# A change to a kernel

A Trainium2 kernel in raw Bass. Each change is traced through the code before it is run; then its result is given, and at the end why.

## The inputs

From the reference program:

~~~python
kernel_name = 'mk_decoder_postln_d1_seqx_r4_871be3'
~~~

The reference program's inputs, by name, type and shape:

~~~text
x: float32 [4, 1024, 256]
ctx_1024: float32 [4, 154, 256]
L0_attn_Wq: float32 [16, 256, 64]
L0_attn_Wk: float32 [16, 256, 64]
L0_attn_Wv: float32 [16, 256, 64]
L0_attn_Wp: float32 [1024, 256]
L0_attn_bp: float32 [256]
L0_xattn_conv_w: float32 [4, 256, 256]
L0_xattn_conv_b: float32 [256]
L0_ffn_Wg: float32 [256, 8]
L0_ffn_W1: float32 [8, 256, 1024]
L0_ffn_W2: float32 [8, 1024, 256]
~~~

## The kernel

This version passes the check below. Parts that the changes do not touch are left out, as marked.

~~~python
import concourse.bass as bass
from concourse import mybir
from contextlib import ExitStack
F32 = mybir.dt.float32
F32R = mybir.dt.float32r
ACT = mybir.ActivationFunctionType
ALU = mybir.AluOpType
AX = mybir.AxisListType
P = 128
BANK = 512
HILO = 2
QK_BITES = 4
# ... lines 13 to 20 left out
def wait(eng, sem, value):
    if isinstance(value, int) and value <= 0:
        return
    eng.wait_ge(sem, value)
# ... lines 25 to 28 left out
def build_constants(nc, ctx):
    ident = ctx.enter_context(nc.sbuf_tensor("ident", [P, P], F32))
    ident_zeroed = ctx.enter_context(nc.semaphore("ident_zeroed"))
    ident_ready = ctx.enter_context(nc.semaphore("ident_ready"))
    passed = ctx.enter_context(nc.semaphore("passed"))
    return ident, ident_zeroed, ident_ready, passed
def build_attention(nc, x, xT_parts, Wq, Wk, Wv, o_dram, const, xT, qk_hi, qk_lo, early):
    B, _, _, KC, N = xT_parts.shape
    H, D, E = Wq.shape
    TILES = N // P
    HP = TILES
    CH = BANK // P
    PAIR_T = 2 * TILES
    IT_T = 2 * PAIR_T
    ITS = B * H // 4
# ... lines 44 to 48 left out
    T_PAIRS = TILES // 2
    GROUPS = B * T_PAIRS
    ASM = 12
    assert 2 * E == P and HP == 8 and SCALE == 0.125
    ident, ident_zeroed, ident_ready, _ = const
    FIRST_WORK = [("x^T", g) for g in range(T_PAIRS)] + [("bite", k) for k in range(QK_BITES)]
    rest = iter(range(T_PAIRS, GROUPS))
    FIRST_WORK += [("x^T", next(rest)) for _ in range(T_PAIRS)]
    for k in range(V_BITES):
        FIRST_WORK.append(("bite", QK_BITES + k))
        FIRST_WORK += [("x^T", next(rest)) for _ in range((GROUPS - 2 * T_PAIRS) // V_BITES)]
    with ExitStack() as ctx:
        def sb(name, shape, dt=F32):
            return ctx.enter_context(nc.sbuf_tensor(name, shape, dt))
        def sem(name):
            return ctx.enter_context(nc.semaphore(name))
        w_raw = sb("w_raw", [P, 2, KC, 2 * E])
        w_hi = sb("w_hi", [P, 2, KC, 2 * E], F32R)
        w_lo = sb("w_lo", [P, 2, KC, 2 * E], F32R)
        wv_raw = sb("wv_raw", [P, KC, 4 * E])
        wv_hi = sb("wv_hi", [P, KC, 4 * E], F32R)
        wv_lo = sb("wv_lo", [P, KC, 4 * E], F32R)
# ... lines 71 to 79 left out
        o_out = sb("o_out", [P, 2, TILES, 2 * E])
# ... lines 81 to 83 left out
        scores = [ctx.enter_context(nc.psum_tensor(f"scores{i}", [P, N], F32)) for i in range(2)]
        pT_ps = [ctx.enter_context(nc.psum_tensor(f"pT_ps{i}", [P, CH, P], F32)) for i in range(2)]
        av_ps = ctx.enter_context(nc.psum_tensor("av_ps", [P, BANK], F32))
        misc_ps = ctx.enter_context(nc.psum_tensor("misc_ps", [P, BANK], F32))
        x_tok = [buf.rearrange("p (t d) -> p t d", d=D)
                 for buf in (probs[:, :, :].rearrange("p a n -> p (a n)"),
                             o_out[:, :, :, :].rearrange("p a t e -> p (a t e)"))]
        def xT_place(b):
# ... lines 92 to 95 left out
            both = (pT_lo[:, b - 1].rearrange("p m n -> p (m n)")
                    .rearrange("p (a k n) -> p a k n", a=HILO, k=KC))
            return both[:, 0], both[:, 1]
        FIRST_BANKS = (misc_ps, av_ps)
        xT_ps = [bank[:, 0:BANK].rearrange("p (k n) -> p k n", k=KC) for bank in scores]
        x_in = [sem(f"x_in{b}") for b in range(B)]
# ... lines 102 to 104 left out
        xT_stored = [sem(f"xT_stored{b}") for b in range(B)]
# ... lines 106 to 145 left out
        def bites_before(it, pair, u):
            return bites_to(pair, it) + (V_BITES if pair == 0 else 0) + sum(x < u for x in BITE_SLOTS[pair])
        def v_view(bank):
            return bank[:, :].rearrange("p (m a h e) -> p a m h e", m=2, a=2, h=2)
# ... lines 150 to 153 left out
        def _(sp):
            def load_w(g, head):
                wait_then(sp, w_split, g, const[3])
                for i, w in enumerate((Wq, Wk)):
                    for k in range(KC):
# ... lines 159 to 161 left out
            def load_wv(it, head):
                wait_then(sp, wv_split, it, const[3])
                for k in range(KC):
# ... lines 165 to 222 left out
            def load_x(b):
                wait(sp, x_transposed, T_PAIRS * (b - 1))
                sp.dma_start(x_tok[b % 2], x[b].rearrange("(t p) d -> p t d", p=P)).then_inc(x_in[b], 16)
            load_x(0)
            load_w(0, 0)
            load_wv(0, 0)
            load_x(1)
            load_w(1, 2)
            load_x(2)
# ... lines 232 to 235 left out
            load_x(3)
            for b in (1, 2, 3, 0):
                store_xT(b)
            for b in range(B):
# ... lines 240 to 250 left out
            early.load_o(sp, 0)
            early.load_o(sp, 1)
            store_o(PAIRS - 1, 1, B - 1, H - 2)
            sp.wait_ge(o_stored, 16 * PAIRS)
        @block.gpsimd
        def _(pool):
# ... lines 257 to 274 left out
            pool.memset(ident[:, :], 0.0).then_inc(ident_zeroed, 1)
            pool.wait_ge(ident_zeroed, 1)
            pool.affine_select(out=ident[:, :], in_=ident[:, :], compare_op=ALU.not_equal, fill=1.0,
# ... lines 278 to 286 left out
        def _(pe):
# ... lines 288 to 290 left out
            def bite(g, k, of_it, bank):
                if k < QK_BITES:
# ... lines 293 to 295 left out
                    for n, (w, part) in enumerate(((w_hi, 0), (w_lo, 0), (w_hi, 1))):
                        for kc in range(KC):
                            last = pe.matmul(bank[:, :], w[:, i, kc, :], xT[:, part, kc, cols],
                                             start=(n == 0 and kc == 0), stop=(n == 2 and kc == KC - 1))
                else:
                    wait(pe, wv_split, of_it + 1)
                    for m in range(2):
                        mt = 2 * (k - QK_BITES) + m
                        for n, (w, part) in enumerate(((wv_hi, 0), (wv_lo, 0), (wv_hi, 1))):
                            for kc in range(KC):
                                last = pe.matmul(bank[:, m * 4 * E:(m + 1) * 4 * E],
                                                 xT[:, part, kc, mt * P:(mt + 1) * P], w[:, kc, :],
                                                 start=(n == 0 and kc == 0), stop=(n == 2 and kc == KC - 1))
                last.then_inc(bite_ready, 1)
            def score(it, tt):
                T = it * IT_T + tt
                pair, u = divmod(tt, PAIR_T)
                h, j = divmod(u, TILES)
# ... lines 314 to 318 left out
                for c in range(N // BANK):
                    cols = slice(c * BANK, (c + 1) * BANK)
                    pe.matmul(scores[tt % 2][:, cols], q, k_hh[:, par, h, cols], start=True, stop=False)
                    last = pe.matmul(scores[tt % 2][:, cols], q, k_ll[:, par, h, cols], start=False, stop=True)
                last.then_inc(scores_ready, 1)
            def slot(it, tt):
# ... lines 325 to 329 left out
                if exists(it, tt):
                    wait(pe, probs_ready, T + 1)
                    for half in range(2):
                        wait(pe, pT_lo_done, 2 * T + half - 1)
                        for m in range(CH):
                            mt = half * CH + m
                            last = pe.transpose(pT_ps[half][:, m, :], probs[:, tt % 2, mt * P:(mt + 1) * P],
                                                ident[:, :])
                        last.then_inc(pT_ready, 1)
                if (not first or tt >= CH) and exists(it, tt, -CH):
# ... lines 340 to 350 left out
                    for mt in (2 * part, 2 * part + 1):
                        v = v_st[:, 2 * vpar, mt, h].rearrange("p a e -> p (a e)")
                        pe.matmul(av_ps[:, :], v, pT_hi[:, cpar, mt, :], start=(mt == 0), stop=False)
                        last = pe.matmul(av_ps[:, :], v, pT_lo[:, cpar, mt, :], start=False, stop=(mt == HP - 1))
                    if part == CH - 1:
                        last.then_inc(av_ready, 1)
# ... lines 357 to 362 left out
                if tt % CH == 0 and (not first or tt >= 2 * CH) and exists(it, tt, -2 * CH):
# ... lines 364 to 370 left out
                    for m in range(CH):
                        last = pe.transpose(misc_ps[:, m * P:(m + 1) * P],
                                            oT[:, (tt // CH) % 2, m * P:(m + 1) * P], ident[:, :])
                    last.then_inc(fold_ready, 1)
            pe.wait_ge(ident_ready, 1)
            for kind, n in FIRST_WORK:
# ... lines 377 to 380 left out
                else:
# ... lines 382 to 384 left out
                    for t in range(2):
                        for k in range(KC):
                            last = pe.transpose(xT_ps[n % 2][:, k, t * P:(t + 1) * P],
                                                x_tok[b % 2][:, 2 * i + t, k * P:(k + 1) * P], ident[:, :])
                    last.then_inc(x_transposed, 1)
# ... lines 390 to 394 left out
        def _(act):
            def bite_hi(g, k, of_it, before, bank):
                wait(act, bite_ready, before + 1)
                if k < QK_BITES:
                    i, c = divmod(k, 2)
                    wait(act, qk_laid, 16 * ASM * g)
                    act.activation(qk_hi[:, i, c * BANK:(c + 1) * BANK], bank[:, :], ACT.Copy,
                                   scale=SCALE if i == 0 else 1.0).then_inc(bite_hi_done, 1)
                else:
                    wait(act, av_ready, 8 * of_it - 4)
                    wait(act, v_moved, 16 * of_it)
                    act.activation(v_part(k, 0), v_view(bank), ACT.Copy).then_inc(bite_hi_done, 1)
# ... lines 407 to 413 left out
            def slot(it, tt):
# ... lines 415 to 420 left out
                if tt % CH == 0 and (not first or tt >= 2 * CH) and exists(it, tt, -2 * CH):
# ... lines 422 to 424 left out
                    act.activation(oT[:, (tt // CH) % 2, :], av_ps[:, :], ACT.Copy).then_inc(oT_done, 1)
# ... lines 426 to 430 left out
                if exists(it, tt):
# ... lines 432 to 434 left out
                    for half in range(2):
                        wait(act, pT_ready, 2 * T + half + 1)
                        act.activation(pT_hi[:, (tt // CH) % 2, half * CH:(half + 1) * CH,
                                             (tt % CH) * P:(tt % CH + 1) * P],
                                       pT_ps[half][:, :, :], ACT.Copy).then_inc(pT_hi_done, 1)
            for kind, n in FIRST_WORK:
                if kind == "bite":
                    bite_hi(0, n, 0, n, FIRST_BANKS[n % 2])
                else:
                    b, i = divmod(n, T_PAIRS)
                    act.wait_ge(x_transposed, n + 1)
                    act.activation(xT_place(b)[0][:, :, i * 2 * P:(i + 1) * 2 * P], xT_ps[n % 2], ACT.Copy
# ... lines 447 to 450 left out
        def _(dve):
            def bite_lo(k, before, bank):
                wait(dve, bite_hi_done, before + 1)
                if k < QK_BITES:
                    i, c = divmod(k, 2)
                    cols = slice(c * BANK, (c + 1) * BANK)
                    dve.scalar_tensor_tensor(out=qk_lo[:, i, cols], in0=bank[:, :],
                                             scalar=SCALE if i == 0 else 1.0, in1=qk_hi[:, i, cols].bitcast(F32),
                                             op0=ALU.mult, op1=ALU.subtract).then_inc(bite_lo_done, 1)
                else:
                    dve.tensor_tensor(v_part(k, 1), v_view(bank), v_part(k, 0).bitcast(F32), ALU.subtract
# ... lines 462 to 467 left out
            def slot(it, tt):
# ... lines 469 to 474 left out
                if tt % CH == 1 and (not first or tt >= 2 * CH) and exists(it, tt, -2 * CH - 1):
# ... lines 476 to 483 left out
                    dve.tensor_reduce(o_sum[:, :, :], misc_ps[:, :].rearrange("p (m a e) -> p m e a", m=CH, a=2),
                                      AX.X, ALU.add).then_inc(fold_read, 1)
# ... lines 486 to 489 left out
                    dve.tensor_tensor(o_out[:, fpair, half * CH:(half + 1) * CH, h * E:(h + 1) * E],
                                      o_sum[:, :, :], inv_sum[:, :].rearrange("p (m a) -> p m a", a=1)
                                      .broadcast_to([P, CH, E]), ALU.mult).then_inc(o_done, 1)
# ... lines 493 to 515 left out
class ForProjection:
    RING = 3
    TILES = 2
    def __init__(self, nc, ctx, xT, qk_hi, qk_lo, o_dram, Wp):
        HE, D = Wp.shape
        CC = HE // P
# ... lines 522 to 527 left out
        self.o_tok = [qk_lo[:, i].bitcast(F32) for i in range(self.TILES)]
# ... lines 529 to 535 left out
    def load_o(self, sp, s):
        sp.dma_start(self.o_tok[s % self.RING], self.o_rows[s * P:(s + 1) * P, :]).then_inc(self.o_in[s % self.RING], 16)
    def split_wp_high(self, act):
        act.wait_ge(self.wp_in, 32)
        act.activation(self.wp_hi, self.wp_raw, ACT.Copy).then_inc(self.wp_hi_done, 1)
# ... lines 541 to 543 left out
class ExpertWeights:
    def __init__(self, nc, ctx, W1, W2):
        _, D, HID = W1.shape
        self.W1, self.W2 = W1, W2
        shapes = ([P, D // P, HID], [P, HID // P, D])
# ... lines 549 to 554 left out
    def load(self, sp, i, e):
        W = (self.W1, self.W2)[i]
        sp.dma_start(self.raw[i][:, :, :], W[e].rearrange("(k p) n -> p k n", p=P)).then_inc(self.loaded[i], 16)
    def split_high(self, act, i, e):
        act.wait_ge(self.loaded[i], 16 * (e + 1))
        act.activation(self.high[i][:, :, :], self.raw[i][:, :, :], ACT.Copy).then_inc(self.high_done[i], 1)
    def split_low(self, pool, i, e):
        pool.wait_ge(self.high_done[i], e + 1)
        pool.tensor_tensor(self.low[i][:, :, :], self.raw[i][:, :, :], self.high[i][:, :, :].bitcast(F32),
                           ALU.subtract).then_inc(self.split[i], 1)
def build_project_route(nc, o_dram, x, bp, ctx_in, conv_w, conv_b, Wg, x2, xe_dram, early, weights, const):
    B, N, D = x.shape
    HE = o_dram.shape[2]
    CC = HE // P
    S = ctx_in.shape[1]
    RATE = conv_w.shape[0]
    TILES = B * N // P
    TB = N // P
    HALF = N // 2
    TC = (S - RATE) // RATE + 1
    KC = D // P
    EX = Wg.shape[1]
    CAP = N // EX
    HT = HALF // P
    CT, CP = divmod(HALF - TC, P)
    MT, MP = divmod(N - S, P)
    SC = S - P * (TB - 1 - MT)
# ... lines 582 to 590 stand in the diff
    with ExitStack() as ctx:
        def sb(name, shape, dt=F32):
            return ctx.enter_context(nc.sbuf_tensor(name, shape, dt))
        def psum(name, shape):
            return ctx.enter_context(nc.psum_tensor(name, shape, F32))
        def sem(name):
            return ctx.enter_context(nc.semaphore(name))
        wp_hi, wp_lo, wp_split, o_in = early.wp_hi, early.wp_lo, early.wp_split, early.o_in
        bp_all = sb("bp_all", [P, D])
        eps = sb("eps", [P, 1])
        o_tok = early.o_tok + [sb("o_tok", [P, HE])[:, :]]
        oT_hi = sb("oT_hi", [P, LAG + 1, CC, P], F32R)
        oT_lo = sb("oT_lo", [P, LAG + 1, CC, P], F32R)
        x1 = sb("x1", [P, TILES, D])
        stats = sb("stats1", [P, 2, 6])
        moments = sb("moments1", [P, 2, 2])
        root = sb("root1", [P, 2])
        scale = sb("scale1", [P, 2])
# ... lines 609 to 615 stand in the diff
        scale2 = sb("scale2", [P, TB])
        before = sb("before", [P, P])
        ones = sb("ones", [P, P])
        rank = sb("rank", [P, EX])
        lower = sb("lower", [P, EX, EX])
        base = sb("base", [P, B, EX])
        logits = sb("logits", [P, TB, EX])
        top = sb("top", [P, TB])
        gates = sb("gates", [P, TB, EX])
# ... lines 625 to 640 left out
        inside = sb("inside", [P, TB, EX])
        kept = sb("kept", [P, TB, EX])
        row = sb("row", [P, TB])
        send_to = sb("send_to", [P, TILES], mybir.dt.uint32)
        oT_ps = [psum(f"oT_ps{i}", [P, CC, P]) for i in range(2)]
# ... lines 646 to 653 stand in the diff
        consts_set = sem("consts_set")
        x_in = [sem(f"x1_x_in{b}") for b in range(B)]
        xb_done = sem("xb_done")
        oT_ready = sem("oT_ready")
        oT_hi_done = sem("oT_hi_done")
        oT_lo_done = sem("oT_lo_done")
# ... lines 660 to 666 left out
        weights_in = sem("weights_in")
        moved = [sem(f"moved{b}") for b in range(B)]
        new_in = [sem(f"new_in{b}") for b in range(B)]
        old_cleared = sem("old_cleared")
        old_ready = sem("old_ready")
# ... lines 672 to 677 stand in the diff
        root2_done = sem("root2_done")
        x2_done = sem("x2_done")
        x2T_ready = sem("x2T_ready")
        x2T_done = sem("x2T_done")
        logits_ready = sem("logits_ready")
# ... lines 683 to 689 left out
        sent = sem("sent")
        block = ctx.enter_context(nc.Block())
        x1_b = x1[:, :, :].rearrange("p (b t) d -> p b t d", b=B)
        x2_b = x2[:, :, 0:D].rearrange("p (b t) d -> p b t d", b=B)
        MOVES = 4
# ... lines 695 to 726 stand in the diff
                                         ((slice(0, P - SM), HT, TB - 1), (slice(SM, P), HT + 1)),
                                         ((slice(P - SM, P), HT, TB - 2), (slice(0, SM), HT + 2))):
                            n = dst[2] - dst[1]
                            sp.dma_start(x2_b[dst[0], b, dst[1]:dst[2], :], x1_b[src[0], b, src[1]:src[1] + n, :]
                                         ).then_inc(moved[b], 16)
        @block.gpsimd
        def _(pool):
            pool.memset(eps[:, :], 1e-5).then_inc(consts_set, 1)
            pool.memset(ones[:, :], 1.0).then_inc(consts_set, 1)
            pool.wait_ge(bp_in, 16)
            bias = bp_all[:, :].rearrange("p (a d) -> p a d", a=1).broadcast_to([P, TB, D])
            for b in range(B):
                pool.wait_ge(x_in[b], 16)
                pool.tensor_tensor(x1_b[:, b], x1_b[:, b], bias, ALU.add).then_inc(xb_done, 1)
                if b == 0:
                    pool.memset(old_T[:, :, :, :], 0.0).then_inc(old_cleared, 1)
                    pool.iota(rank[:, :], pattern=[[-1, EX]], base=EX, channel_multiplier=0,
                              allow_small_or_imprecise_dtypes=True).then_inc(consts_set, 1)
                    pool.iota(base[:, :, :], pattern=[[CAP, B], [B * CAP, EX]], base=0, channel_multiplier=0,
                              allow_small_or_imprecise_dtypes=True).then_inc(consts_set, 1)
                    pool.iota(x2[:, :, ID:ID + 1].bitcast(mybir.dt.uint32), pattern=[[P, TILES]], base=0,
                              channel_multiplier=1).then_inc(consts_set, 1)
# ... lines 749 to 752 left out
                    pool.affine_select(out=lower[:, :, :],
                                       in_=ones[:, 0:EX * EX].rearrange("p (e f) -> p e f", e=EX),
                                       compare_op=ALU.is_gt, fill=0.0, base=0, pattern=[[1, EX], [-1, EX]],
                                       channel_multiplier=0).then_inc(consts_set, 1)
# ... lines 757 to 815 stand in the diff
                    pe.matmul(logits_ps, ones[:, :], tiles_before[:, 0:TB, :], start=False, stop=True)
                    pe.matmul(total_ps, ones[:, :], tiles_before[:, TB, :], start=True,
                              stop=True).then_inc(count_ready, 1)
            for s in range(SLOTS):
                if s < TILES:
                    pe.wait_ge(o_in[s % RING], 16 * (s // RING + 1))
                    wait(pe, oT_lo_done, s - 1)
                    for c in range(CC):
# ... lines 824 to 831 stand in the diff
                        pe.wait_ge(wp_split, 1)
                    ring = tile % (LAG + 1)
                    pe.wait_ge(oT_lo_done, tile + 1)
                    wait(pe, z_done, tile - 1)
                    for n, (a, w) in enumerate(((oT_hi, wp_hi), (oT_hi, wp_lo), (oT_lo, wp_hi))):
                        for c in range(CC):
# ... lines 838 to 859 stand in the diff
                if s < TILES:
# ... lines 861 to 871 stand in the diff
                    act.wait_ge(moments_done, tile + 1)
                    act.activation(root[:, par:par + 1], moments[:, par, 1:2], ACT.Sqrt,
                                   bias=eps[:, :]).then_inc(root_done, 1)
        @block.vector
        def _(dve):
# ... lines 877 to 881 left out
            def spread(a):
                return a[:, :].rearrange("p (t a) -> p t a", a=1).broadcast_to([P, TB, EX])
            def over_tokens(a):
                return a[:, :].rearrange("p (a e) -> p a e", a=1).broadcast_to([P, TB, EX])
            def place_old(b):
                dve.wait_ge(old_ready, b + 1)
                dve.wait_ge(old_cleared, 1)
# ... lines 889 to 905 stand in the diff
                dve.wait_ge(stats2_done, TB * (b + 1))
                for t in range(TB):
                    dve.bn_aggr(moments2[:, t, :], stats2[:, t, :]).then_inc(moments2_done, 1)
            def norm(b):
                dve.wait_ge(root2_done, b + 1)
                step(dve.reciprocal(scale2[:, :], root2[:, :]))
                for t in range(TB):
# ... lines 913 to 919 stand in the diff
                step(dve.tensor_reduce(top[:, :], gates[:, :, :], AX.X, ALU.add))
                step(dve.reciprocal(inv[:, :], top[:, :]))
                step(dve.tensor_tensor(gates[:, :, :], gates[:, :, :], spread(inv), ALU.mult))
                step(dve.tensor_reduce(gate[:, :], gates[:, :, :], AX.X, ALU.max))
                step(dve.tensor_tensor(work[:, :, :], gates[:, :, :], spread(gate), ALU.is_ge))
                dve.wait_ge(consts_set, CONSTS)
                step(dve.tensor_tensor(work[:, :, :], work[:, :, :], over_tokens(rank), ALU.mult))
                step(dve.tensor_reduce(first[:, :], work[:, :, :], AX.X, ALU.max))
                step(dve.tensor_tensor(mask[:, :, :], over_tokens(rank), spread(first), ALU.is_equal))
                step(dve.memset(tiles_before[:, 0, :], 0.0))
                for t in range(1, TB + 1):
                    ins = dve.tensor_tensor(tiles_before[:, t, :], tiles_before[:, t - 1, :], mask[:, t - 1, :],
                                            ALU.add)
                    if t < TB:
                        step(ins)
                ins.then_inc(mask_done, 1)
            def find_rows(b):
                tiles = slice(b * TB, (b + 1) * TB)
                base_b = base[:, b, :].rearrange("p (a e) -> p a e", a=1).broadcast_to([P, TB, EX])
                dve.wait_ge(count_ready, b + 1)
                dve.tensor_scalar(taken[:, :], total_ps, float(CAP), None, ALU.min)
                dve.tensor_scalar(dropped[:, :, :], logits_ps, -float(CAP), 0.0, ALU.add, ALU.max)
                dve.tensor_tensor(number[:, :, :], logits_ps, base_b, ALU.add)
                step(dve.scalar_tensor_tensor(out=kept[:, :, :], in0=logits_ps, scalar=float(CAP),
                                              in1=mask[:, :, :], op0=ALU.is_lt, op1=ALU.mult))
                dve.sem_inc(count_read, 1)
                dve.tensor_scalar(spare[:, :], taken[:, :], -1.0, float(CAP), ALU.mult, ALU.add)
                dve.tensor_tensor(spare_row[:, :], taken[:, :], base[:, b, :], ALU.add)
                dve.tensor_reduce(dropped_before[:, :], dropped[:, :, :], AX.X, ALU.add)
                dve.tensor_reduce(keep[:, :], kept[:, :, :], AX.X, ALU.add)
                step(dve.tensor_tensor(work[:, :, :], number[:, :, :], kept[:, :, :], ALU.mult))
                dve.tensor_reduce(row[:, :], work[:, :, :], AX.X, ALU.add)
                dve.tensor_tensor(x2[:, tiles, GATE:GATE + 1], gate[:, :].rearrange("p (t a) -> p t a", a=1),
                                  keep[:, :].rearrange("p (t a) -> p t a", a=1), ALU.mult)
                step(dve.tensor_tensor(triangle[:, :, :], lower[:, :, :],
                                       spare[:, :].rearrange("p (a f) -> p a f", a=1).broadcast_to([P, EX, EX]),
                                       ALU.mult))
                step(dve.tensor_reduce(spare_before[:, :], triangle[:, :, :], AX.X, ALU.add))
# ... lines 958 to 960 left out
                step(dve.tensor_tensor(work[:, :, :], number[:, :, :], over_tokens(spare_row), ALU.add))
                step(dve.scalar_tensor_tensor(out=inside[:, :, :], in0=number[:, :, :], scalar=0.0,
                                              in1=inside[:, :, :], op0=ALU.is_ge, op1=ALU.mult))
                step(dve.tensor_tensor(work[:, :, :], work[:, :, :], inside[:, :, :], ALU.mult))
                step(dve.tensor_reduce(place[:, :], work[:, :, :], AX.X, ALU.add))
                step(dve.tensor_scalar(keep[:, :], keep[:, :], -1.0, 1.0, ALU.mult, ALU.add))
# ... lines 967 to 975 stand in the diff
                    ring = s % (LAG + 1)
                    dve.tensor_tensor(oT_lo[:, ring], oT_ps[s % 2][:, :, :], oT_hi[:, ring].bitcast(F32),
                                      ALU.subtract).then_inc(oT_lo_done, 1)
                tile = s - LAG - 1
                if 0 <= tile < TILES:
                    par = tile % 2
                    dve.wait_ge(root_done, tile + 1)
                    dve.reciprocal(scale[:, par:par + 1], root[:, par:par + 1]).then_inc(scale_done, 1)
# ... lines 984 to 998 stand in the diff
                    dve.wait_ge(y_ready, tile + 1)
                    dve.wait_ge(xb_done, tile // TB + 1)
                    dve.tensor_tensor(x1[:, tile, :], y_ps[par][:, :], x1[:, tile, :], ALU.add).then_inc(z_done, 1)
                    dve.wait_ge(z_done, tile + 1)
                    dve.bn_stats(stats[:, par, :], x1[:, tile, :]).then_inc(stats_done, 1)
                    dve.wait_ge(stats_done, tile + 1)
                    wait(dve, x1_done, tile - 1)
                    dve.bn_aggr(moments[:, par, :], stats[:, par, :]).then_inc(moments_done, 1)
def build_experts(nc, weights, xe_dram, out, const):
    EX, D, HID = weights.W1.shape
    B, N, _ = out.shape
    KC = D // P
    HC = HID // P
    ROWL = xe_dram.shape[1]
    ID, GATE = D, D + 1
    R = B * N // EX
    RT = R // P
    XE_RING = 3
    assert R == BANK
    ident = const[0]
    with ExitStack() as ctx:
        def sb(name, shape, dt=F32):
            return ctx.enter_context(nc.sbuf_tensor(name, shape, dt))
        def sem(name):
            return ctx.enter_context(nc.semaphore(name))
        def split_pair(name, shape):
            return sb(name + "_hi", shape, F32R), sb(name + "_lo", shape, F32R)
        w1, w2 = zip(weights.high, weights.low)
        w1_split, w2_split = weights.split
        xe = sb("xe", [P, XE_RING, RT, ROWL])
        xeT = split_pair("xeT", [P, KC, R])
        h_act = sb("h_act", [P, 2, R])
        h = split_pair("h", [P, HC, R])
        y = sb("y", [P, 2, RT, D])
        eps = sb("eps3", [P, 1])
        stats = sb("stats3", [P, 2, RT, 6])
# ... lines 1035 to 1037 left out
        xeT_ps = ctx.enter_context(nc.psum_tensor("xeT_ps", [P, KC, R], F32))
        h_ps = [ctx.enter_context(nc.psum_tensor(f"h_ps{i}", [P, R], F32)) for i in range(2)]
        y_ps = [ctx.enter_context(nc.psum_tensor(f"y_ps{i}", [P, D], F32)) for i in range(RT)]
# ... lines 1041 to 1062 left out
        LAST = HC - 1
        products = ((0, 0), (0, 1), (1, 0))
        @block.sync
        def _(sp):
# ... lines 1067 to 1072 left out
            for e in range(1, EX):
                sp.wait_ge(w1_split, e)
                weights.load(sp, 0, e)
                sp.wait_ge(w2_split, e)
                weights.load(sp, 1, e)
# ... lines 1078 to 1080 left out
        def _(pool):
            def split_w1(e):
                wait(pool, h_ready, HC * e)
                weights.split_low(pool, 0, e)
            def split_w2(e):
                wait(pool, y_ready, RT * e)
                weights.split_low(pool, 1, e)
# ... lines 1088 to 1104 left out
        def _(pe):
            def transpose_rows(e):
                pe.wait_ge(xe_in[e % XE_RING], 16 * (e // XE_RING + 1))
                wait(pe, xeT_done, e)
                for k in range(KC):
                    for t in range(RT):
                        last = pe.transpose(xeT_ps[:, k, t * P:(t + 1) * P], xe[:, e % XE_RING, t, k * P:(k + 1) * P],
                                            ident[:, :])
                last.then_inc(xeT_ready, 1)
            transpose_rows(0)
            for e in range(EX):
                pe.wait_ge(xeT_done, e + 1)
                pe.wait_ge(w1_split, e + 1)
                for c in range(HC):
                    n = e * HC + c
                    wait(pe, gelu_done, n - 1)
                    for i, (a, b) in enumerate(products):
                        for k in range(KC):
                            last = pe.matmul(h_ps[n % 2][:, :], w1[a][:, k, c * P:(c + 1) * P], xeT[b][:, k, :],
                                             start=(i == 0 and k == 0), stop=(i == 2 and k == KC - 1))
                    last.then_inc(h_ready, 1)
# ... lines 1126 to 1129 left out
                for chunks in (range(LAST), range(LAST, HC)):
                    pe.wait_ge(h_done, HC * e + chunks[-1] + 1)
                    for t in range(RT):
                        for c in chunks:
                            for i, (a, b) in enumerate(products):
                                last = pe.matmul(y_ps[t][:, :], h[a][:, c, t * P:(t + 1) * P], w2[b][:, c, :],
                                                 start=(c == 0 and i == 0), stop=(c == LAST and i == 2))
                        if chunks[-1] == LAST:
                            last.then_inc(y_ready, 1)
        @block.scalar
        def _(act):
            def split_w1(e):
                wait(act, h_ready, HC * e)
                weights.split_high(act, 0, e)
            def split_w2(e):
                wait(act, y_ready, RT * e)
                weights.split_high(act, 1, e)
            def rows_high(e):
                act.wait_ge(xeT_ready, e + 1)
                wait(act, h_ready, HC * e)
                act.activation(xeT[0][:, :, :], xeT_ps[:, :, :], ACT.Copy).then_inc(xeT_hi_done, 1)
# ... lines 1151 to 1172 left out
        def _(dve):
# ... lines 1174 to 1178 left out
            def add_rows(e):
                for t in range(RT):
# ... lines 1181 to 1183 left out
                    dve.scalar_tensor_tensor(out=y[:, e % 2, t, :], in0=y_ps[t][:, :], scalar=rows[:, GATE:GATE + 1],
                                             in1=rows[:, 0:D], op0=ALU.mult, op1=ALU.add).then_inc(z_done, 1)
                for t in range(RT):
                    dve.wait_ge(z_done, RT * e + t + 1)
                    dve.bn_stats(stats[:, e % 2, t, :], y[:, e % 2, t, :]).then_inc(stats_done, 1)
                wait(dve, out_done, RT * (e - 1))
                for t in range(RT):
                    dve.wait_ge(stats_done, RT * e + t + 1)
                    dve.bn_aggr(moments[:, e % 2, t, :], stats[:, e % 2, t, :]).then_inc(moments_done, 1)
            def norm(e):
                dve.wait_ge(root_done, e + 1)
                dve.reciprocal(scale[:, e % 2, :], root[:, e % 2, :]).then_inc(scale_done, 1)
                dve.wait_ge(scale_done, e + 1)
                for t in range(RT):
                    dve.tensor_scalar(y[:, e % 2, t, :], y[:, e % 2, t, :], moments[:, e % 2, t, 0:1],
                                      scale[:, e % 2, t:t + 1], ALU.subtract, ALU.mult).then_inc(out_done, 1)
            rows_low(0)
            for e in range(EX):
# ... lines 1202 to 1211 left out
                if e > 0:
                    norm(e - 1)
                add_rows(e)
            norm(EX - 1)
def build(nc, x, ctx_in, Wq, Wk, Wv, Wp, bp, conv_w, conv_b, Wg, W1, W2, out):
    B, N, D = x.shape
    H, _, E = Wq.shape
    HID = W1.shape[2]
    TILES = B * N // P
    ROWL = D + 4
    xT_parts = nc.dram_tensor("xT_parts", [B, P, HILO, D // P, N], F32, kind="Internal").ap()
    o_dram = nc.dram_tensor("o_tokens", [B, N, H * E], F32, kind="Internal").ap()
    xe_dram = nc.dram_tensor("expert_rows", [B * N, ROWL], F32, kind="Internal").ap()
    with ExitStack() as ctx:
        const = build_constants(nc, ctx)
        xT = ctx.enter_context(nc.sbuf_tensor("xT", [P, HILO, D // P, N], F32R))
# ... lines 1228 to 1231 left out
        weights = ExpertWeights(nc, ctx, W1, W2)
        with nc.sbuf_tensor("x2", [P, TILES, ROWL], F32) as x2:
            build_project_route(nc, o_dram, x, bp, ctx_in, conv_w, conv_b, Wg, x2, xe_dram, early, weights, const)
        build_experts(nc, weights, xe_dram, out, const)
_INS = ['x', 'ctx_1024', 'L0_attn_Wq', 'L0_attn_Wk', 'L0_attn_Wv', 'L0_attn_Wp', 'L0_attn_bp',
        'L0_xattn_conv_w', 'L0_xattn_conv_b', 'L0_ffn_Wg', 'L0_ffn_W1', 'L0_ffn_W2']
def kernel(**inputs):
# ... lines 1239 to 1244 left out
    for name in _INS:
        a = _np.ascontiguousarray(inputs[name])
        arrays[f"in_{name}_dram"] = a
        args.append(nc.dram_tensor(f"in_{name}_dram", a.shape, _mybir.dt.from_np(a.dtype), kind="ExternalInput").ap())
    shape = inputs['x'].shape
    args.append(nc.dram_tensor("out_dram", shape, _mybir.dt.float32, kind="ExternalOutput").ap())
# ... lines 1251 to 1253 left out
~~~

## The check

Each version is built for the chip and then run in the instruction-level simulator with its race detector on. The run must end, and the outputs must be finite and agree with the reference within bounds. A version can fail by a data race, a semaphore race, a deadlock, NaN or inf, wrong values, a read of memory that it has not written, or a refusal by the build. The simulator fills memory that was never written with NaN and refuses most reads of bytes that still belong to an earlier tile.

## Change 1, to the kernel above

~~~diff
--- before.py
+++ after.py
@@ -582,9 +582,11 @@
     SM = S % P
     RING = early.RING
     LAG = 2
-    STAGES = 14
-    SLOTS = TILES + STAGES
-    MOVE, OLD, COMP, NORM, X2T, GATES, PLACES = 3, 4, 5, 5, 8, 12, 13
+    STEADY = dict(move=3, old=4, comp=5, stats=5, norm=6, x2T=8, gates=12, places=13)
+    LAST = dict(old=1, comp=2, move=2, stats=3, norm=4, x2T=5, gates=7, places=8)
+    SLOTS = TILES + LAST["places"] + 1
+    GROUP = {b: 2 for b in range(B - 1)}
+    GROUP[B - 1] = 4
     assert CT == HT - 1 and MT == TB - 2 and CP + TC == P and SC + MP == P and S == P + SM and MP + SM == P
     ident, _, _, _ = const
     ID, GATE = D, D + 1
@@ -609,7 +611,7 @@
         cw = sb("cw", [P, RATE, KC, D])
         wg = sb("wg", [P, KC, EX])
         old_T = sb("old_T", [P, RATE, KC, P])
-        x2T = sb("x2T", [P, 2, KC, P])
+        x2T = sb("x2T", [P, 4, KC, P])
         stats2 = sb("stats2", [P, TB, 6])
         moments2 = sb("moments2", [P, TB, 2])
         root2 = sb("root2", [P, TB])
@@ -646,8 +648,16 @@
         y_ps = [psum(f"y1_ps{i}", [P, D]) for i in range(2)]
         wide_ps = psum("wide_ps", [P, 2, KC, P])
         thin_ps = psum("thin_ps", [P, BANK])
-        old_ps = wide_ps[:, :, :, :].rearrange("p a k n -> p (a k n)").rearrange("p (k n) -> p k n", k=KC)
-        comp_ps = wide_ps[:, 0].rearrange("p k n -> p (k n)")
+        def old_ps(b):
+            bank = oT_ps[0][:, 0:4] if b == B - 1 else wide_ps[:, :, :, :].rearrange("p a k n -> p (a k) n")
+            return bank.rearrange("p a n -> p (a n)").rearrange("p (k n) -> p k n", k=KC)
+        def comp_ps(b):
+            bank = oT_ps[0][:, 4:6] if b == B - 1 else wide_ps[:, 0]
+            return bank.rearrange("p k n -> p (k n)")
+        def x2T_ps(b):
+            if b == B - 1:
+                return oT_ps[1][:, :, :].rearrange("p (a k) n -> p a k n", k=KC)
+            return wide_ps[:, :, :, :]
         logits_ps = thin_ps[:, 0:TB * EX].rearrange("p (t e) -> p t e", t=TB)
         total_ps = thin_ps[:, TB * EX:(TB + 1) * EX]
         bp_in = sem("bp_in")
@@ -672,6 +682,7 @@
         old_placed = sem("old_placed")
         comp_ready = sem("comp_ready")
         sum_done = sem("sum_done")
+        half_sum_done = sem("half_sum_done")
         comp_added = sem("comp_added")
         stats2_done = sem("stats2_done")
         moments2_done = sem("moments2_done")
@@ -695,32 +706,46 @@
         NEW = 3
         CONSTS = 8
         def stages(s):
-            return [(b, s - TB * (b + 1)) for b in range(B) if 0 <= s - TB * (b + 1) < STAGES]
+            found = []
+            for b in range(B):
+                for name, k in (LAST if b == B - 1 else STEADY).items():
+                    groups = TB // GROUP[b] if name == "x2T" else 1
+                    i = s - TB * (b + 1) - k
+                    if 0 <= i < groups:
+                        found.append((b, name, i))
+            return found
+        def groups_before(b, i):
+            return sum(TB // GROUP[c] for c in range(b)) + i
         @block.sync
         def _(sp):
             def load_o(s):
                 wait(sp, oT_ready, s - RING + 1)
                 sp.dma_start(o_tok[s % RING], early.o_rows[s * P:(s + 1) * P, :]).then_inc(o_in[s % RING], 16)
-            load_o(2)
-            for b in range(B):
+            def load_x(b):
                 sp.dma_start(x1_b[:, b], x[b].rearrange("(t p) d -> p t d", p=P)).then_inc(x_in[b], 16)
-                if b == 0:
-                    sp.dma_start(bp_all[:, :], bp.rearrange("(a n) -> a n", a=1).broadcast_to([P, D])
-                                 ).then_inc(bp_in, 16)
-            sp.dma_start(cw[:, :, :, :], conv_w.rearrange("r (k p) d -> p r k d", p=P)).then_inc(weights_in, 16)
-            sp.dma_start(wg[:, :, :], Wg.rearrange("(k p) e -> p k e", p=P)).then_inc(weights_in, 16)
-            for b in range(B):
+            def load_new(b):
                 sp.dma_start(x2_b[CP:P, b, CT, :], conv_b.rearrange("(a n) -> a n", a=1).broadcast_to([TC, D])
                              ).then_inc(new_in[b], 16)
                 sp.dma_start(x2_b[MP:P, b, MT, :], ctx_in[b, 0:SC, :]).then_inc(new_in[b], 16)
                 sp.dma_start(x2_b[:, b, TB - 1, :], ctx_in[b, SC:S, :]).then_inc(new_in[b], 16)
-            for i in range(2):
-                weights.load(sp, i, 0)
+            load_o(2)
+            load_x(0)
+            sp.dma_start(bp_all[:, :], bp.rearrange("(a n) -> a n", a=1).broadcast_to([P, D])).then_inc(bp_in, 16)
             for s in range(SLOTS):
                 if s + RING < TILES:
                     load_o(s + RING)
-                for b, k in stages(s):
-                    if k == MOVE:
+                if s == 1:
+                    sp.dma_start(cw[:, :, :, :], conv_w.rearrange("r (k p) d -> p r k d", p=P)
+                                 ).then_inc(weights_in, 16)
+                    sp.dma_start(wg[:, :, :], Wg.rearrange("(k p) e -> p k e", p=P)).then_inc(weights_in, 16)
+                if s % TB == 3 and s // TB + 1 < B:
+                    load_x(s // TB + 1)
+                if s % TB == 5 and s // TB < B:
+                    load_new(s // TB)
+                if s in (TB, TB + 2):
+                    weights.load(sp, (s - TB) // 2, 0)
+                for b, name, _ in stages(s):
+                    if name == "move":
                         sp.wait_ge(x1_done, TB * (b + 1))
                         for dst, src in (((slice(0, P - TC), 0, HT), (slice(TC, P), 0)),
                                          ((slice(P - TC, P), 0, HT - 1), (slice(0, TC), 1)),
@@ -757,59 +782,60 @@
             for b in range(B):
                 pool.wait_ge(new_in[b], 16 * NEW)
                 pool.wait_ge(moved[b], 16 * MOVES)
-                for t in range(0, TB, 2):
+                for t in range(0, HT if b == B - 1 else TB, 2):
                     pool.tensor_tensor(x2_b[:, b, t:t + 2], x2_b[:, b, t:t + 2], x1_b[:, b, t:t + 2], ALU.add
                                        ).then_inc(sum_done, 1)
                 for c in ([b - 1] if b > 0 else []) + ([b] if b == B - 1 else []):
-                    if c == B - 1:
-                        for i in range(2):
-                            weights.split_low(pool, i, 0)
                     pool.wait_ge(rows_ready, c + 1)
                     for t in range(c * TB, (c + 1) * TB):
                         pool.indirect_dma_start(
                             out=xe_dram[:, :], out_offset=bass.IndirectOffsetOnAxis(ap=send_to[:, t:t + 1], axis=0),
                             in_=x2[:, t, :], in_offset=None).then_inc(sent, 16)
+                if b == B - 2:
+                    for i in range(2):
+                        weights.split_low(pool, i, 0)
             pool.wait_ge(sent, 16 * TILES)
         @block.tensor
         def _(pe):
-            def transposes(b, k):
-                if k == OLD:
+            def transposes(b, name, i):
+                if name == "old":
                     pe.wait_ge(x1_done, TB * b + HT + 2)
-                    wait(pe, x2T_done, TB // 2 * b)
+                    if b == B - 1:
+                        pe.wait_ge(oT_lo_done, TILES)
+                    else:
+                        wait(pe, x2T_done, groups_before(b, 0))
                     for kc in range(KC):
                         for t in range(2):
-                            last = pe.transpose(old_ps[:, kc, t * P:(t + 1) * P],
+                            last = pe.transpose(old_ps(b)[:, kc, t * P:(t + 1) * P],
                                                 x1_b[:, b, HT + t, kc * P:(kc + 1) * P], ident[:, :])
                     last.then_inc(old_ready, 1)
-                if k == COMP:
+                if name == "comp":
                     pe.wait_ge(weights_in, 32)
                     pe.wait_ge(old_placed, b + 1)
                     for r in range(RATE):
                         for kc in range(KC):
-                            last = pe.matmul(comp_ps, old_T[:, r, kc, :], cw[:, r, kc, :],
+                            last = pe.matmul(comp_ps(b), old_T[:, r, kc, :], cw[:, r, kc, :],
                                              start=(r == 0 and kc == 0), stop=(r == RATE - 1 and kc == KC - 1))
                     last.then_inc(comp_ready, 1)
-                i = k - X2T
-                if 0 <= i < TB // 2:
+                if name == "x2T":
                     pe.wait_ge(comp_added, b + 1)
-                    pe.wait_ge(x2_done, TB * b + 2 * i + 2)
-                    wait(pe, x2T_done, TB // 2 * b + i)
-                    for t in range(2):
+                    wait(pe, x2T_done, groups_before(b, i))
+                    for t in range(GROUP[b]):
+                        pe.wait_ge(x2_done, TB * b + GROUP[b] * i + t + 1)
                         for kc in range(KC):
-                            last = pe.transpose(wide_ps[:, t, kc, :],
-                                                x2_b[:, b, 2 * i + t, kc * P:(kc + 1) * P], ident[:, :])
+                            last = pe.transpose(x2T_ps(b)[:, t, kc, :],
+                                                x2_b[:, b, GROUP[b] * i + t, kc * P:(kc + 1) * P], ident[:, :])
                     last.then_inc(x2T_ready, 1)
-            def products(b, k):
-                i = k - X2T
-                if 0 <= i < TB // 2:
-                    pe.wait_ge(x2T_done, TB // 2 * b + i + 1)
+            def products(b, name, i):
+                if name == "x2T":
+                    pe.wait_ge(x2T_done, groups_before(b, i) + 1)
                     wait(pe, count_read, b)
-                    for t in range(2):
+                    for t in range(GROUP[b]):
                         for kc in range(KC):
-                            last = pe.matmul(logits_ps[:, 2 * i + t, :], x2T[:, t, kc, :], wg[:, kc, :],
+                            last = pe.matmul(logits_ps[:, GROUP[b] * i + t, :], x2T[:, t, kc, :], wg[:, kc, :],
                                              start=(kc == 0), stop=(kc == KC - 1))
                     last.then_inc(logits_ready, 1)
-                if k == GATES:
+                if name == "gates":
                     pe.wait_ge(consts_set, CONSTS)
                     pe.wait_ge(mask_done, b + 1)
                     pe.matmul(logits_ps, before[:, :], mask[:, :, :], start=True, stop=False)
@@ -824,8 +850,8 @@
                         last = pe.transpose(oT_ps[s % 2][:, c, :], o_tok[s % RING][:, c * P:(c + 1) * P],
                                             ident[:, :])
                     last.then_inc(oT_ready, 1)
-                for b, k in stages(s):
-                    transposes(b, k)
+                for stage in stages(s):
+                    transposes(*stage)
                 tile = s - LAG
                 if 0 <= tile < TILES:
                     if tile == 0:
@@ -838,22 +864,21 @@
                             last = pe.matmul(y_ps[tile % 2][:, :], a[:, ring, c, :], w[:, c, :],
                                              start=(n == 0 and c == 0), stop=(n == 2 and c == CC - 1))
                     last.then_inc(y_ready, 1)
-                for b, k in stages(s):
-                    products(b, k)
+                for stage in stages(s):
+                    products(*stage)
         @block.scalar
         def _(act):
             act.wait_ge(consts_set, 1)
-            def stage(b, k):
-                if k == NORM:
+            def stage(b, name, i):
+                if name == "stats":
                     act.wait_ge(moments2_done, TB * (b + 1))
                     act.activation(root2[:, :], moments2[:, :, 1], ACT.Sqrt, bias=eps[:, :]).then_inc(root2_done, 1)
-                i = k - X2T
-                if 0 <= i < TB // 2:
-                    n = TB // 2 * b + i
+                if name == "x2T":
+                    n = groups_before(b, i)
                     act.wait_ge(x2T_ready, n + 1)
                     wait(act, logits_ready, n)
-                    act.activation(x2T[:, :, :, :], wide_ps[:, :, :, :], ACT.Copy).then_inc(x2T_done, 1)
-                if k == GATES:
+                    act.activation(x2T[:, 0:GROUP[b], :, :], x2T_ps(b), ACT.Copy).then_inc(x2T_done, 1)
+                if name == "gates":
                     act.wait_ge(shifted, b + 1)
                     act.activation(gates[:, :, :], logits[:, :, :], ACT.Exp).then_inc(exp_done, 1)
             for s in range(SLOTS):
@@ -861,11 +886,10 @@
                     act.wait_ge(oT_ready, s + 1)
                     wait(act, y_ready, s - LAG)
                     act.activation(oT_hi[:, s % (LAG + 1)], oT_ps[s % 2][:, :, :], ACT.Copy).then_inc(oT_hi_done, 1)
-                for b, k in stages(s):
-                    stage(b, k)
-                if s == TILES + LAG:
-                    for i in range(2):
-                        weights.split_high(act, i, 0)
+                for b_name_i in stages(s):
+                    stage(*b_name_i)
+                if s in (2 * TB + 4, 2 * TB + 6):
+                    weights.split_high(act, (s - 2 * TB - 4) // 2, 0)
                 tile = s - LAG
                 if 0 <= tile < TILES:
                     par = tile % 2
@@ -889,17 +913,24 @@
                 wait(dve, comp_ready, b)
                 for kc in range(KC):
                     last = dve.tensor_copy(old_T[:, :, kc, CP:P],
-                                           old_ps[:, kc, 0:TC * RATE].rearrange("p (t r) -> p r t", r=RATE))
+                                           old_ps(b)[:, kc, 0:TC * RATE].rearrange("p (t r) -> p r t", r=RATE))
                 last.then_inc(old_placed, 1)
             def norm_stats(b):
+                if b == B - 1:
+                    dve.wait_ge(new_in[b], 16 * NEW)
+                    dve.wait_ge(moved[b], 16 * MOVES)
+                    dve.tensor_tensor(x2_b[:, b, HT:], x2_b[:, b, HT:], x1_b[:, b, HT:], ALU.add
+                                      ).then_inc(half_sum_done, 1)
                 dve.wait_ge(sum_done, TB // 2 * b + CT // 2 + 1)
                 dve.wait_ge(comp_ready, b + 1)
-                dve.tensor_tensor(x2_b[:, b, CT, :], comp_ps, x2_b[:, b, CT, :], ALU.add
+                dve.tensor_tensor(x2_b[:, b, CT, :], comp_ps(b), x2_b[:, b, CT, :], ALU.add
                                   ).then_inc(comp_added, 1)
                 wait(dve, x2_done, TB * b)
                 for t in [t for t in range(TB) if t != CT] + [CT]:
                     if t == CT:
                         dve.wait_ge(comp_added, b + 1)
+                    elif b == B - 1 and t >= HT:
+                        dve.wait_ge(half_sum_done, 1)
                     else:
                         dve.wait_ge(sum_done, TB // 2 * b + t // 2 + 1)
                     dve.bn_stats(stats2[:, t, :], x2_b[:, b, t, :]).then_inc(stats2_done, 1)
@@ -913,7 +944,7 @@
                     dve.tensor_scalar(x2_b[:, b, t, :], x2_b[:, b, t, :], moments2[:, t, 0:1],
                                       scale2[:, t:t + 1], ALU.subtract, ALU.mult).then_inc(x2_done, 1)
             def choose(b):
-                dve.wait_ge(logits_ready, TB // 2 * (b + 1))
+                dve.wait_ge(logits_ready, groups_before(b + 1, 0))
                 step(dve.tensor_reduce(top[:, :], logits_ps, AX.X, ALU.max))
                 dve.tensor_tensor(logits[:, :, :], logits_ps, spread(top), ALU.subtract).then_inc(shifted, 1)
                 dve.wait_ge(exp_done, b + 1)
@@ -967,9 +998,10 @@
                 step(dve.tensor_tensor(place[:, :], place[:, :], keep[:, :], ALU.mult))
                 step(dve.tensor_tensor(row[:, :], row[:, :], place[:, :], ALU.add))
                 dve.tensor_copy(send_to[:, tiles], row[:, :]).then_inc(rows_ready, 1)
+            steps_of = dict(old=place_old, stats=norm_stats, norm=norm, gates=choose)
             for s in range(SLOTS):
-                for b, k in stages(s):
-                    if k == PLACES:
+                for b, name, _ in stages(s):
+                    if name == "places":
                         find_rows(b)
                 if s < TILES:
                     dve.wait_ge(oT_hi_done, s + 1)
@@ -984,15 +1016,9 @@
                     dve.wait_ge(scale_done, tile + 1)
                     dve.tensor_scalar(x1[:, tile, :], x1[:, tile, :], moments[:, par, 0:1],
                                       scale[:, par:par + 1], ALU.subtract, ALU.mult).then_inc(x1_done, 1)
-                for b, k in stages(s):
-                    if k == OLD:
-                        place_old(b)
-                    elif k == NORM:
-                        norm_stats(b)
-                    elif k == NORM + 1:
-                        norm(b)
-                    elif k == GATES:
-                        choose(b)
+                for b, name, _ in stages(s):
+                    if name in steps_of:
+                        steps_of[name](b)
                 tile = s - LAG
                 if 0 <= tile < TILES:
                     par = tile % 2
~~~

### Trace

1. The hunks in order.
 - Constants: stage numbers become tables `STEADY` and `LAST`, with `SLOTS = TILES + 9` and `GROUP` 2 or 4.
 - `x2T` grows from 2 to 4 tiles.
 - `old_ps`, `comp_ps`, `x2T_ps` become functions. For the last batch they point into `oT_ps[0]` and `oT_ps[1]`.
 - A new semaphore `half_sum_done`.
 - `stages(s)` yields (b, name, i), and `groups_before` is added. On sync, loads of `x`, `cw`, `wg`, `conv_b`/`ctx_in` and expert weights move into the slot loop.
 - gpsimd: the last batch adds only half its tiles, and `split_low` moves to b == B-2.
 - tensor: stages by name, group sizes 2 or 4.
 - scalar: same, with `split_high` at slots 2*TB+4 and 2*TB+6.
 - vector: `old_ps(b)`, a half sum in `norm_stats`, the `choose` count, and dispatch by name.

2. Shapes. `load_x(3)` and `for b in (1, 2, 3, 0)` in attention give B = 4. `HP = TILES` with `HP == 8` gives N = 1024. `xT_ps` splits a 512-wide bank by KC into pieces that take 2*P columns, so KC = 2 and D = 256. `o_tok` comes from `qk_lo[:, i]`, N wide, so HE = 1024 and CC = 8. In the route phase TB = 8, TILES = 32, HT = 4, CT = 3, RING = 3, LAG = 2, SLOTS = 41.

3. PSUM views. `oT_ps[0]` is [P, 8, 128] fp32, 4096 bytes, two banks. `[:, 0:4]` is the first bank and `[:, 4:6]` starts at byte 2048, in the second. `old_ps(3)` reshapes 512 columns to (2, 256), `comp_ps(3)` has 256 columns, and `x2T_ps(3)` is (4, 2, 128). Each matmul stays in one bank. The shapes close.

4. Is the last batch's reuse of `oT_ps` ordered? `old` for b=3 is slot 32+1 = 33 and waits `oT_lo_done, TILES`, the last DVE read of both buffers. That DVE read itself followed `oT_hi_done`, so ACT's read is done too. `x2T` for b=3 waits `comp_added, 4`, later still. Closed.

5. Do the last stages fit? b=3: old 33, comp and move 34, stats 35, norm 36, x2T 37 and 38, gates 39, places 40. Tile 31's `x1_done` comes at slot 34 (tile = s-3), and the old stage needs only 24+4+2 = 30, met at slot 32. Slot 40 is within SLOTS. b=2: x2T slots 32 to 35, gates 36, places 37. At slot 37 the b=3 products wait `count_read, 3`, which `find_rows(2)` gives at the head of DVE slot 37. `choose(2)` waits `groups_before(3, 0)` = 12 = 3*4 increments. The final count is 14 = 12 + 2. Closed.

6. Half sum. gpsimd adds t = 0..3 for b=3, so `sum_done` reaches 12+2 = 14. DVE asks for 4*3 + 3//2 + 1 = 14, and for t ≥ 4 uses `half_sum_done`. The counts agree.

7. The sync queue has moved loads. New conditions: `if s % TB == 3 and s // TB + 1 < B: load_x(s // TB + 1)`. This gives `load_x(1)` at s=3, `load_x(2)` at s=11, `load_x(3)` at s=19. Before, all four were queued ahead of the slot loop with no waits. Who needs `x_in[3]`?

8. The gpsimd program, unchanged there: `for b in range(B): pool.wait_ge(x_in[b], 16)` and then `pool.tensor_tensor(x1_b[:, b], ...)`. Constants are made inside `if b == 0`. The next loop, at the same indentation, is `for b in range(B): pool.wait_ge(new_in[b], 16 * NEW)` with the adds that raise `sum_done`. So the first `sum_done` increment stands behind the wait on `x_in[3]`. A wait stops its issuing queue; gpsimd cannot go on to the second loop.

9. Who needs `sum_done` before sync reaches s=19? Stats of b=0 fall at s = 8 + 5 = 13. DVE in slot 13 calls `norm_stats(0)`: `dve.wait_ge(sum_done, TB // 2 * b + CT // 2 + 1)` = 0 + 1 + 1 = 2. Is this satisfiable without `x_in[3]`? By step 8, no.

10. How far does DVE get? In slot 13 it has done the `oT_lo` subtraction of tile 13, so `oT_lo_done` = 14. The z addition of tile 11 comes after the stages of slot 13, so `z_done` = 11 (tiles 0..10).

11. How far does PE get? Slot 14: `wait(pe, oT_lo_done, 13)` passes; the projection of tile 12 waits `oT_lo_done` 13 and `z_done` 11, both met. Slot 15: `wait(pe, oT_lo_done, 14)` passes and tile 15 is transposed, `oT_ready` = 16. Then tile 13 waits `z_done` 12, which stays at 11. PE stops in slot 15. `oT_ready` cannot pass 16.

12. How far does sync get? At slot s it calls `load_o(s + 3)`, which waits `oT_ready, s + 1`. Slot 11's move of b=0 waits `x1_done` 8, met in DVE slot 10 (tile 7). Slot 13 issues `load_new(1)`. Slot 15 needs 16, met. Slot 16 needs `oT_ready` 17, never met. Sync stops three slots before `load_x(3)`.

13. Could another path break the ring? `x_in[3]` is incremented in the printed code only by `load_x(3)`. Lines 749 to 752 are left out but lie inside `if b == 0`, between constant setup instructions. They do not change the nesting of the printed loops. ACT does not supply `sum_done` or `z_done`. The cycle: DVE waits `sum_done` from gpsimd; gpsimd waits `x_in[3]` from sync; sync waits `oT_ready` 17 from PE; PE waits `z_done` 12 from DVE. It needs no particular timing.

14. Does anything fail sooner, in slots 0 to 15? `cw` and `wg` are issued at s=1; comp of b=0 at slot 13 waits `weights_in, 32`. `load_new(0)` at s=5 writes `x2` rows no move writes, with `new_in[0]` waited on. Expert weight loads at s = 8 and 10 write their own raw buffers. `load_x(1)` at s=3 writes fresh `x1` tiles, and DVE waits `xb_done, tile // TB + 1` before adding tile 8. `x2T` grows by 2 KiB per partition; the full SBUF total cannot be formed from the printed lines. None fails.

15. Later changes, briefly: `split_high` at slots 20 and 22 and `split_low` after b=2 pair through `high_done`; they are not reached.

16. Weighing: the last-batch PSUM reuse and counts hold. The staggered load of `x` contradicts the gpsimd loop that wants all four batches before any sum. This is met in slot 13 on every schedule, so the forecast is a hang; the only rival is an unseen space limit at build.

Verdict before the run: it deadlocks (chance of passing: 3 in 100).

### Result

The version deadlocked.

~~~text
DeadlockException: Deadlock detected!
simulate(): machine quiescent with 43 timeline(s) still parked — deadlock:
  core 0 I-5860: parked on SemWait { wait: SyncWait { sync_type: semaphore, id: 158, ant_name: Some("oT_ready"), wait_mode: sem_ge_imm, wait_value: Some(17), wait_reg: None }, receive_overhead_ns: 0 }
  core 0 I-5927: parked on SemWait { wait: SyncWait { sync_type: semaphore, id: 156, ant_name: Some("x1_x_in3"), wait_mode: sem_ge_imm, wait_value: Some(16), wait_reg: None }, receive_overhead_ns: 35 }
  core 0 I-6569: parked on SemWait { wait: SyncWait { sync_type: semaphore, id: 162, ant_name: Some("z1_done"), wait_mode: sem_ge_imm, wait_value: Some(12), wait_reg: None }, receive_overhead_ns: 29 }
~~~

## Trying a fix

Step 13 names this cycle. `oT_ready` 17 is sync's wait, `x1_x_in3` 16 is gpsimd's, and `z1_done` 12 is PE's; DVE's `sum_done` wait closes it. The repair must let gpsimd sum batch 0 before it waits for batch 3, while the loads of `x` stay staggered.

~~~diff
--- before.py
+++ after.py
@@ -761,7 +761,9 @@
             pool.wait_ge(bp_in, 16)
             bias = bp_all[:, :].rearrange("p (a d) -> p a d", a=1).broadcast_to([P, TB, D])
-            for b in range(B):
+            def add_bias(b):
                 pool.wait_ge(x_in[b], 16)
                 pool.tensor_tensor(x1_b[:, b], x1_b[:, b], bias, ALU.add).then_inc(xb_done, 1)
+            for b in range(2):
+                add_bias(b)
                 if b == 0:
                     pool.memset(old_T[:, :, :, :], 0.0).then_inc(old_cleared, 1)
@@ -786,4 +788,6 @@
                     pool.tensor_tensor(x2_b[:, b, t:t + 2], x2_b[:, b, t:t + 2], x1_b[:, b, t:t + 2], ALU.add
                                        ).then_inc(sum_done, 1)
+                if b + 2 < B:
+                    add_bias(b + 2)
                 for c in ([b - 1] if b > 0 else []) + ([b] if b == B - 1 else []):
                     pool.wait_ge(rows_ready, c + 1)
~~~

Before the sums of batch 0, gpsimd now needs only `x_in[1]`, loaded at slot 3. Bias 2 follows the move of slot 11 and is needed at DVE slot 18. Bias 3 follows the move of slot 19, precedes the `rows_ready` wait and is needed at slot 26. `xb_done` still reaches 4 in batch order. The main risk is a later race or a wrong value in the last batch's new stages, which the deadlock hid. Chance of passing: 86 in 100.

The patched version passed the check.

The run confirms that the cycle is gone and that the last batch's stages pass the check; the patched version was not run on a chip. The patch cures the fault and keeps the staggered loads. It gives up some freedom: the adds for batches 2 and 3 now wait for the moves of batches 0 and 1. The forecast's "needs only `x_in[1]`" is too narrow: `x_in[0]`, `bp_in`, `new_in[0]` and `moved[0]` are needed too.

## Why change 1 failed

In the kernel before the change the same gpsimd loop was safe, because all four `x` loads were issued before the slot loop.

The rule comes from the code: a queue parked on a wait does not reach its later increments. The Trainium skill's page "Debugging Trainium Hangs" lists unsatisfiable semaphore waits as a cause of hangs, so a chip would hang too (not run).

The trace in hindsight. The forecast of a deadlock was right. Steps 8 and 9 decided it by asking what stands ahead of the first `sum_done` increment, and steps 10 to 12 gave the counts at which the other queues stop. Step 13 rested partly on left-out lines, placed inside `if b == 0`, and the result agrees with it. Step 14 left the space total open; the run reached the simulator, so the build accepted the 2 KiB growth of `x2T`. The last-batch stages of steps 4 to 6 and the weight splits of step 15 were not completed in the failing run, but the patched version keeps those lines and passed.

To carry over. When up-front loads are moved into a slot loop that itself waits, check each consumer queue for increments that stand behind waits on the later loads. For each one, ask whether the loading queue can reach the slot that issues those loads without that increment, directly or through other queues.
